# A change to a kernel

A Trainium2 kernel in raw Bass. Each change is traced through the code before it is run; then its result is given, and at the end why.

## The inputs

From the reference program:

~~~python
kernel_name = 'mk_flamingo_gated_d4_seqx_r8_2e169e'
~~~

The reference program's inputs, by name, type and shape:

~~~text
x: float32 [16, 56, 256]
ctx_2048: float32 [16, 1500, 256]
mask_BxSxS2_ff0: float32 [16, 56, 1500]
mask_1xSxS2_ff0: float32 [1, 56, 1500]
g_xattn: float32 [4]
g_ffn: float32 [4]
L0_ffn_w_gate_up: float32 [1408, 256]
L0_ffn_w_down: float32 [256, 704]
L1_xattn_Wq: float32 [256, 256]
L1_xattn_Wg: float32 [256, 256]
L1_xattn_bg: float32 [256]
L1_xattn_Wkv: float32 [512, 256]
L1_xattn_Wo: float32 [256, 256]
L1_ffn_ln1_w: float32 [256]
L1_ffn_ln2_w: float32 [256]
L1_ffn_Wq: float32 [256, 4096]
L1_ffn_Wk: float32 [256, 512]
L1_ffn_Wv: float32 [256, 512]
L1_ffn_Wo: float32 [4096, 256]
L1_ffn_Wr: float32 [256, 32]
L1_ffn_expert_bias: float32 [32]
L1_ffn_Wg: float32 [32, 256, 128]
L1_ffn_Wu: float32 [32, 256, 128]
L1_ffn_Wd: float32 [32, 128, 256]
L1_ffn_Wsg: float32 [256, 128]
L1_ffn_Wsu: float32 [256, 128]
L1_ffn_Wsd: float32 [128, 256]
L2_xattn_wq: float32 [256, 256]
L2_xattn_bq: float32 [256]
L2_xattn_wk: float32 [256, 256]
L2_xattn_bk: float32 [256]
L2_xattn_wv: float32 [256, 256]
L2_xattn_bv: float32 [256]
L2_xattn_wo: float32 [256, 256]
L2_xattn_bo: float32 [256]
L2_ffn_W_fc: float32 [1024, 256]
L2_ffn_W_proj: float32 [256, 1024]
L3_xattn_Wq: float32 [256, 2048]
L3_xattn_bq: float32 [2048]
L3_xattn_Wk: float32 [256, 512]
L3_xattn_bk: float32 [512]
L3_xattn_Wv: float32 [256, 512]
L3_xattn_bv: float32 [512]
L3_xattn_Wo: float32 [2048, 256]
L3_xattn_qn_w: float32 [128]
L3_xattn_kn_w: float32 [128]
L3_ffn_expert_bias: float32 [8]
L3_ffn_gate_w: float32 [8, 256]
L3_ffn_w1: float32 [8, 128, 256]
L3_ffn_w2: float32 [8, 256, 128]
L3_ffn_w3: float32 [8, 128, 256]
L3_ffn_sw1: float32 [128, 256]
L3_ffn_sw2: float32 [256, 128]
L3_ffn_sw3: float32 [128, 256]
~~~

## The kernel

This version passes the check below. Parts that the changes do not touch are left out, as marked.

~~~python
from contextlib import ExitStack
import numpy as np
import concourse.bass as bass
from concourse import mybir
F32 = mybir.dt.float32
BF16 = mybir.dt.bfloat16
F32R = mybir.dt.float32r
ALU = mybir.AluOpType
ACT = mybir.ActivationFunctionType
AX = mybir.AxisListType
B, SQ, D, SK = 16, 56, 256, 1500
PAIRS = B // 2
SLOT = 64
TOKENS = B * SQ
# ... lines 15 to 17 left out
THIRD = SK // 3
HEADS = 16
ROUND = 12582912.0
# ... lines 21 to 35 left out
    inv = 1.0 / np.float32(10000.0) ** (np.arange(0, 128, 2, dtype=np.float32) / np.float32(128))
# ... lines 37 to 41 left out
class Tally:
    def __init__(self):
        self.n = 0
    def __call__(self):
        self.n += 1
        return self.n
class Stage:
    def __init__(self, nc, ctx, name, sems, kept="", side=None):
        self.nc, self.ctx, self.name, self.side = nc, ctx, name, side
# ... lines 51 to 55 left out
    def sb(self, name, shape, dt=F32):
        return self.ctx.enter_context(self.nc.sbuf_tensor(f"{self.name}_{name}", shape, dt, side=self.side))
    def ps(self, name, shape, dt=F32):
        return self.ctx.enter_context(self.nc.psum_tensor(f"{self.name}_{name}", shape, dt))
# ... lines 60 to 62 left out
        for n, after in zip(nums, nums[1:] + [None]):
# ... lines 64 to 69 left out
    def __init__(self, nc, ctx, name, weights, side=None):
        self.ctx = ctx
        self.st = Stage(nc, ctx, name, "weights_in", side=side)
# ... lines 73 to 95 left out
def every_row(source):
    return source.unsqueeze(0).to_broadcast([128, source.shape[0]])
# ... lines 98 to 115 left out
def spread(col, shape):
    return col.unsqueeze(2).to_broadcast([col.shape[0], col.shape[1], shape])
# ... lines 118 to 123 left out
    def __init__(self, st, i=""):
# ... lines 125 to 135 left out
    v.tensor_scalar(ln.var[:, :], ln.mv[:, 1:2], 1e-5, None, ALU.add).then_inc(s["var_ready"], 1)
# ... lines 137 to 140 left out
def layernorm_vector(v, s, step, ln, x_tile, n=0):
# ... lines 142 to 145 left out
    g.tensor_tensor(ln.rstd[:, :], ln.var[:, :], minus_half[:, 0:1], ALU.pow).then_inc(s["rstd_ready"], 1)
def transpose_pair(pe, out_bank, src, ident):
    pe.transpose(out_bank[:, 0:128], src[:, 0:128], ident)
    return pe.transpose(out_bank[:, 128:256], src[:, 128:256], ident)
def quantise_vector(v, s, step, src, scratch, q, scale, inv):
    v.tensor_reduce(scale, src, AX.X, ALU.max, apply_absolute_value=True).then_inc(s["v"], 1)
    v.wait_ge(s["v"], step())
    v.tensor_scalar(scale, scale, 1.0 / 127.0, 1e-8, ALU.mult, ALU.max).then_inc(s["v"], 1)
    v.wait_ge(s["v"], step())
    v.reciprocal(inv, scale).then_inc(s["v"], 1)
    v.wait_ge(s["v"], step())
    v.tensor_scalar(scratch, src, inv, ROUND, ALU.mult, ALU.add).then_inc(s["v"], 1)
    v.wait_ge(s["v"], step())
    v.tensor_scalar(scratch, scratch, ROUND, 127.0, ALU.subtract, ALU.min).then_inc(s["v"], 1)
    v.wait_ge(s["v"], step())
    v.tensor_scalar(q, scratch, -127.0, None, ALU.max).then_inc(s["q_ready"], 1)
class Banks:
    def __init__(self, st, name, count):
        self.tiles = [st.ps(f"{name}{j}", [128, 512]) for j in range(count)]
        self.filled_sems = [st.sem[f"filled_{name}{j}"] for j in range(count)]
        self.copied_sems = [st.sem[f"copied_{name}{j}"] for j in range(count)]
        self.order = {}
# ... lines 168 to 232 left out
def head_attention(nc, core, kind, w, gate):
    RING = 32
    with ExitStack() as ctx:
        st = Stage(nc, ctx, f"xh{kind}",
                   "stored v here high_done low_done q_high q_low keys_high "
                   "var_ready rstd_ready xn_ready q_ready q_rows neg_max exp_done weighed oT_ready divided added "
                   "ctx_in parts_out values_in0 values_in1 mask_in0 mask_in1 "
                   + bank_sems("s", 4) + " " + bank_sems("t", 3) + " " + bank_sems("o", 1))
        s = st.sem
        sb, tb, ob = Banks(st, "s", 4), Banks(st, "t", 3), Banks(st, "o", 1)
# ... lines 243 to 245 left out
        ctxT = st.sb("ctxT", [128, 2, SK])
# ... lines 247 to 257 left out
        row = st.sb("row", [128, D])
        mask = [st.sb(f"mask{i}", [128, SK if kind == 2 else 2 * THIRD]) for i in range(2 if kind == 2 else 1)]
        if kind == 2:
            keys_high, keys_low = (st.sb(n, [128, 2, SK], F32R) for n in ("keys_high", "keys_low"))
            wkvT_high, wkvT_low = (st.sb(n, [128, 2, 2, D], F32R) for n in ("wkvT_high", "wkvT_low"))
            wqT, woT = st.sb("wqT", [128, 2, D], BF16), st.sb("woT", [128, 2, D], BF16)
# ... lines 264 to 270 stand in the diff
        plan = heads_plan(kind)
        for op, at in plan:
# ... lines 273 to 288 left out
            if op in ("Y", "Y2", "Y3"):
# ... lines 290 to 302 stand in the diff
                    n = 0
                    def load(dst, src):
                        nonlocal n
                        n += 1
                        sy.dma_start(dst, src).then_inc(b["load"], 16)
# ... lines 308 to 334 stand in the diff
                        v.tensor_copy(mask[0][:, 2 * THIRD - SQ:2 * THIRD], c[:, C_ADD0:C_ADD0 + SQ]).then_inc(b["padded"], 1)
# ... lines 336 to 370 stand in the diff
            @block.sync
            def _(sy):
                def context_here(b):
                    if b < B:
                        sy.wait_ge(s["ctx_in"], 16 * (b + 1))
                        sy.sem_inc(s["here"], 1)
# ... lines 377 to 403 left out
            def _(pe):
# ... lines 405 to 424 left out
                def make_values(b, low, high):
                    for i in range(low, high):
                        bank, filled = sb.take(pe, ("v", b, i))
                        for j in range(2):
                            n = 2 * i + j
                            at = slice(n * KC, (n + 1) * KC)
                            parts = [pair for k in range(2) for pair in split_parts(
# ... lines 432 to 519 left out
            def _(v):
# ... lines 521 to 584 left out
                for op, m in plan:
# ... lines 586 to 597 left out
                    elif op == "K":
                        b, h = m
                        for j in range(3):
# ... lines 601 to 603 left out
                            v.scalar_tensor_tensor(out=keys_low[:, h, cols], in0=bank[:, 0:THIRD], scalar=bk_col[:, h:h + 1],
                                                   in1=whole(keys_high[:, h, cols]), op0=ALU.add,
                                                   op1=ALU.subtract).then_inc(copied, 1)
                    elif op == "QB":
                        v.wait_ge(s["q_high"], 2 * m + 2)
                        source = ln.xnT[:, :, :].rearrange("p k (b q) -> p (k b) q", b=2)
                        for h in range(2):
                            high, low = (x[m % 2][:, :, :, h, :].rearrange("p k b q -> p (k b) q") for x in (queries_high, queries_low))
                            v.scalar_tensor_tensor(out=low, in0=source, scalar=c[:, C_PAIR + h:C_PAIR + h + 1], in1=whole(high),
# ... lines 613 to 619 stand in the diff
                            bank, copied = sb.get(v, ("v", m[0], i))
# ... lines 621 to 626 left out
                    elif op == "X":
# ... lines 628 to 648 left out
            def _(a):
                def copy_pair(key, dst, bf=False):
                    bank, copied = sb.get(a, key)
                    src = bank[:, 0:128].bitcast(BF16) if bf else bank[:, 0:D]
# ... lines 653 to 728 left out
        st = Stage(nc, ctx, "xq", "v made var_ready rstd_ready xn_ready w_high w_low squared summed norm_ready scaled "
                                  "q_high q_low stored0 stored1 ctx_in padded mask_in " + bank_sems("s", 4) + " " + bank_sems("t", 4), side="right")
        s = st.sem
        sb, tb = Banks(st, "s", 4), Banks(st, "t", 4)
# ... lines 733 to 740 left out
        wq, bq_all = early.tensors["wq"], early.tensors["bq_all"]
# ... lines 742 to 881 left out
                        a.activation(parts[name][0][:, :, :], early.tensors[name][:, :, :], ACT.Copy).then_inc(s["w_high"], 1)
# ... lines 883 to 913 left out
        to, last = (b + i // 4, 1 - i // 4), (b, i // 4)
# ... lines 915 to 928 left out
        parts = {name: [weights.sb(f"{name}_{part}", [128, 2, 512], F32R) for part in ("high", "low")] for name in ("wk", "wv")}
        ctx_high, ctx_low = (weights.sb(n, [128, 2, SK], F32R) for n in ("ctx_high", "ctx_low"))
        mask = weights.sb("mask", [128, SK])
# ... lines 932 to 934 left out
        st = Stage(nc, ctx, "xg",
                   "made q_in0 q_in1 parts_in0 parts_in1 parts_in2 squared summed norm_ready scaled keys_high "
                   "neg_max exp_done recip p_ready weighed "
                   + bank_sems("s", 4) + " " + bank_sems("t", 3) + " " + bank_sems("o", 1))
        s = st.sem
        sb, tb, ob = Banks(st, "s", 4), Banks(st, "t", 3), Banks(st, "o", 1)
# ... lines 941 to 953 left out
        wo, bk_all = kept.tensors["wo"], kept.tensors["bk_all"]
        bv_col, kn_w = core.column("x3_bv"), core.column("x3_kn")
        plan = grouped_plan()
        for op, at in plan:
# ... lines 958 to 1225 left out
    v.tensor_reduce(scale, src, AX.X, ALU.max, apply_absolute_value=True).then_inc(s["v"], 1)
# ... lines 1227 to 1237 left out
def ffn_int8(nc, core, w, gate):
    INNER, TILES = 704, 8
    WIDE, HALF = 2 * INNER, INNER // 2
    UPS, DOWNS = chunks_of(WIDE), chunks_of(INNER)
    NU, ND = len(UPS), len(DOWNS)
    with ExitStack() as ctx:
        st = Stage(nc, ctx, "f0", "load scaled stored v up_ints down_ints q_ready var_ready rstd_ready xn_ready "
                                  "silu_done hidden most_copied added " + bank_sems("s", 4) + " " + bank_sems("t", 2) + " " + bank_sems("y", 1),
                   kept="up_scales down_scales")
        s = st.sem
        sb, tb, yb = Banks(st, "s", 4), Banks(st, "t", 2), Banks(st, "y", 1)
# ... lines 1249 to 1252 left out
        w_scale, w_inv = st.sb("w_scale", [128, NU + 2]), st.sb("w_inv", [128, NU + 2])
        up_all, down_all = st.sb("up_all", [128, WIDE]), st.sb("down_all", [128, D])
        scale, inv = st.sb("scale", [128, 2 * TILES]), st.sb("inv", [128, 2 * TILES])
        work = st.sb("work", [128, INNER])
        hidden, y = st.sb("hidden", [128, INNER]), st.sb("y", [128, D])
# ... lines 1258 to 1264 left out
            def _(sy):
                sy.dma_start(ups[:, :, :], w["gate_up"].rearrange("(k p) n -> p k n", p=128)).then_inc(s["load"], 16)
                sy.dma_start(downs[:, :, :], w["down"].rearrange("(k p) n -> p k n", p=128)).then_inc(s["load"], 16)
                for i, (first, last, columns, dst, arrived) in enumerate(((0, NU, WIDE, up_all, "up_scales"), (NU, NU + 2, D, down_all, "down_scales"))):
                    cols = slice(128 * first, 128 * first + columns)
                    sy.wait_ge(s["scaled"], i + 1)
                    sy.dma_start(w["scales"][cols].rearrange("(k p) -> p k", p=128), w_scale[:, first:last],
                                 allow_slow_non_contiguous=True).then_inc(s["stored"], 16)
                    sy.wait_ge(s["stored"], 16 * (i + 1))
                    sy.dma_start(dst[:, :], w["scales"][cols].unsqueeze(0).to_broadcast([128, columns])).then_inc(s[arrived], 16)
            @block.vector
            def _(v):
                step = Tally()
                v.wait_ge(s["load"], 32)
                quantise_many(v, s, step, ups[:, :, :], ups_int[:, :, :], w_scale[:, 0:NU], w_inv[:, 0:NU], s["up_ints"])
                quantise_many(v, s, step, downs[:, :, :], downs_int[:, :, :], w_scale[:, NU:NU + 2], w_inv[:, NU:NU + 2],
                              s["down_ints"])
# ... lines 1282 to 1385 left out
                            v.tensor_tensor(hidden[:, :], silu[u % 2][:, :], b_part[u % 2][:, :], ALU.mult).then_inc(s["hidden"], 1)
# ... lines 1387 to 1425 left out
                def _(g):
                    for op, u in plan:
                        if op == "norm":
                            ln = lns[u % 2]
                            layernorm_pool(g, s, ln, core.minus_half, u)
                            g.wait_ge(s["rstd_ready"], u + 1)
# ... lines 1432 to 1439 left out
        u, at = m // tile, m % tile
# ... lines 1441 to 1448 left out
def linear_attention(nc, core, w, gate, ahead):
    HV = D + 1
    PAIR = NKC // 2
    with ExitStack() as ctx:
        st = Stage(nc, ctx, "x1", "load keys_load ones weights_high low_weights high_done low_done var_ready rstd_ready xn_ready exp_q exp_g "
                                  "q_feature g_ready v exp_k cut_k kv_done taken kv_cut gated ctx_in0 ctx_in1 rows_in0 rows_in1 "
                   + bank_sems("s", 3) + " " + bank_sems("o", 4) + " " + bank_sems("t", 1))
        s = st.sem
        sb, ob, tb = Banks(st, "s", 3), Banks(st, "o", 4), Banks(st, "t", 1)
# ... lines 1458 to 1460 left out
        ctxT = [st.sb(f"ctxT{b}", [128, 2, SK]) for b in range(2)]
        ctx_rows = [st.sb(f"ctx_rows{b}", [KC, NKC, HV]) for b in range(2)]
        wqT, wgT, woT = (st.sb(n, [128, 2, D]) for n in ("wqT", "wgT", "woT"))
        wkvT = st.sb("wkvT", [128, 2, 2 * D])
# ... lines 1465 to 1490 left out
        with nc.Block() as block:
# ... lines 1492 to 1597 left out
            def _(v):
# ... lines 1599 to 1635 left out
                def divide(b):
# ... lines 1637 to 1640 left out
                    view = bank[r, 0:272].rearrange("p (h n) -> p h n", h=2)
# ... lines 1642 to 1734 left out
            def _(g):
                for op, m in plan:
                    if op == "L":
                        layernorm_pool(g, s, ln, core.minus_half, m)
                    elif op == "P":
                        g.wait_ge(s["exp_k"], m + 1)
                        g.tensor_scalar(k_exp[m % 4][:, :], k_exp[m % 4][:, :], 1.0, None, ALU.min).then_inc(s["cut_k"], 1)
        st.reset()
# ... lines 1743 to 1760 stand in the diff
        relu, hidden = ([st.sb(f"{n}{i}", [128, HID]) for i in range(2)] for n in ("relu", "hidden"))
        hid_high, hid_low = ([st.sb(f"{n}{i}", [128, HID // 128, 128], F32R) for i in range(2)] for n in ("hid_high", "hid_low"))
        ms, rstd, gated = (st.sb(n, [128, TILES]) for n in ("ms", "h_rstd", "gated"))
# ... lines 1764 to 1814 stand in the diff
                        mm = pe.transpose(view[:, i * 128:(i + 1) * 128], proj[:, k * HID + i * 128:k * HID + (i + 1) * 128],
                                          core.ident_bf[:, :])
                    mm.then_inc(tb.filled_sems[k], 1)
            @block.scalar
            def _(a):
                for i in range(8):
                    j, n = i % 4, i // 4
                    a.wait_ge(sb.filled_sems[j], n + 1)
                    a.activation(fcT[:, :, i * 128:(i + 1) * 128],
                                 sb.tiles[j][:, 0:128].bitcast(BF16).rearrange("p (k n) -> p k n", k=2),
                                 ACT.Copy).then_inc(sb.copied_sems[j], 1)
                for k in range(2):
                    a.wait_ge(tb.filled_sems[k], 1)
                    a.activation(projT[:, :, k * 128:(k + 1) * 128],
                                 tb.tiles[k][:, :].bitcast(BF16).rearrange("p (i n) -> p i n", i=8),
                                 ACT.Copy).then_inc(tb.copied_sems[k], 1)
# ... lines 1831 to 1948 left out
                def _(g):
                    for op, u in plan:
                        if op == "norm":
                            layernorm_pool(g, s, lns[u % 2], core.minus_half, u)
                            g.wait_ge(s["rstd_ready"], u + 1)
                        elif op == "turn":
                            g.wait_ge(s["ms_ready"], u + 1)
                            g.tensor_tensor(rstd[:, u:u + 1], ms[:, u:u + 1], core.minus_half[:, 0:1], ALU.pow).then_inc(s["h_rstd"], 1)
                            g.wait_ge(s["h_rstd"], u + 1)
# ... lines 1958 to 1960 left out
        self.experts, self.k, self.bias, self.normalise = experts, k, bias, normalise
# ... lines 1962 to 1998 left out
def store_weights(sy, s, t, router, dram, before=0):
# ... lines 2000 to 2011 left out
        ahead = [("V", u + 1, 0)] + [("R", u + 1, i) for i in range(9)] if u + 1 < tiles else []
        behind = [("A", u - 1, i) for i in range(4)] if u else []
        late = {n: [(op, u - 1, 0)] for n, op in ((0, "H2"), (1, "H3"), (2, "H1"), (4, "H4"), (7, "H5"))} if u else {}
        early = dict(zip(range(5), [[op] for op in norm(u + 2)] + [[("PT", u + 2, 0)]])) if u + 2 < tiles else {}
# ... lines 2016 to 2021 left out
        ahead = ahead[some:]
# ... lines 2023 to 2030 left out
def transformer_front(nc, core, w, residual, tokT, ahead):
    NH, KV, HD, TILES = 32, 4, 128, 8
    GROUPS = 1 + NH // 4
    with ExitStack() as ctx:
        st = Stage(nc, ctx, "f1a", "made v normed var_ready rstd_ready xn_ready squared ms_ready h_rstd h_ready half_done "
                                   "cos_done swapped turned rope masked exp_done p_ready routed x2_ready tok_ready stored "
                   + bank_sems("s", 4) + " " + bank_sems("t", 3) + " " + bank_sems("a", 1))
        s = st.sem
        sb, tb, ab = Banks(st, "s", 4), Banks(st, "t", 3), Banks(st, "a", 1)
# ... lines 2040 to 2044 left out
        wq, wo, wk, wv, wr, bias_all = (ahead.tensors[k] for k in ("wq", "wo", "wk", "wv", "wr", "bias_all"))
# ... lines 2046 to 2065 left out
            def _(sy):
                ahead.begin(sy)
                ahead.wait(sy)
            @block.vector
            def _(v):
                for tile in probs:
                    v.memset(tile[:, :, :, :], 0.0).then_inc(s["made"], 1)
                v.memset(outT[:, :, :, :], 0.0).then_inc(s["made"], 1)
# ... lines 2074 to 2100 left out
                def _(sy):
                    for u in range(TILES):
                        tb.copied(sy, ("wT", u))
                        store_weights(sy, s, t * TILES + u, router, w["f1_weights"], u)
# ... lines 2105 to 2355 left out
def router_front(nc, core, w, tokT):
    TILES = 8
    with ExitStack() as ctx:
# ... lines 2359 to 2367 left out
            def _(sy):
                sy.dma_start(wr[:, :, :], w["f3_gateT"].rearrange("(k p) n -> p k n", p=128)).then_inc(s["load"], 16)
                sy.dma_start(bias_all[:, :], w["L3_ffn_expert_bias"].unsqueeze(0).to_broadcast([128, 8])).then_inc(s["load"], 16)
                sy.wait_ge(s["load"], 32)
# ... lines 2372 to 2376 left out
        with nc.Fori(0, PAIRS // TILES) as t:
            with nc.Block() as block:
                @block.sync
                def _(sy):
                    for u in range(TILES):
                        tb.copied(sy, ("route", u))
                        store_weights(sy, s, t * TILES + u, router, w["f3_weights"], u)
# ... lines 2384 to 2421 left out
                def _(a):
                    for op, u in plan:
# ... lines 2424 to 2435 left out
                        elif op == "route":
                            if u:
                                a.wait_ge(s["stored"], 16 * u)
                            a.activation(router.weightsT[:, :], bank[0:8, 0:128], ACT.Copy).then_inc(copied, 1)
                @block.gpsimd
                def _(g):
                    for op, u in plan:
                        if op == "norm":
# ... lines 2444 to 2454 stand in the diff
        sums = [[st.ps(f"sum{o}{h}", [128, 512]) for h in range(2)] for o in range(2)]
# ... lines 2456 to 2459 left out
        wgu_high, wgu_low = ([st.sb(f"{n}{i}", [128, 2, 2 * 128], F32R) for i in range(3)] for n in ("wgu_high", "wgu_low"))
        wd_high, wd_low = ([st.sb(f"{n}{i}", [128, D], F32R) for i in range(3)] for n in ("wd_high", "wd_low"))
        tok_high, tok_low = (st.sb(n, [128, 2, TOKENS], F32R) for n in ("tok_high", "tok_low"))
        a_part = [st.sb(f"a_part{i}", [128, HALF]) for i in range(2)]
        b_part = [st.sb(f"b_part{i}", [128, HALF]) for i in range(2)]
# ... lines 2465 to 2470 stand in the diff
            sb.number(("a", n), ("b", n))
        sb.number(*[("y", i) for i in range(PAIRS)])
        def arrived(eng, x):
# ... lines 2474 to 2483 stand in the diff
                        sy.wait_ge(s["wgu_low"], x - RING + 1)
                        sy.wait_ge(s["wd_low"], x - RING + 1)
                        sb.copied(sy, ("b", 2 * (x - RING) + 1))
                    sy.dma_start(wgu[i][:, :, :], wgu_dram[e].rearrange("(k p) n -> p k n", p=128)).then_inc(arrives, 16)
# ... lines 2488 to 2493 stand in the diff
                    x, h = jobs[n]
                    pe.wait_ge(s["wgu_low"], x + 1)
                    half = slice(h * HALF, (h + 1) * HALF)
                    for m, key in enumerate((("a", n), ("b", n))):
                        bank, filled = sb.take(pe, key)
                        cols = slice(m * 128, (m + 1) * 128)
                        pairs = [pair for k in range(2) for pair in split_parts(
                            wgu_high[x % 3][:, k, cols], wgu_low[x % 3][:, k, cols], tok_high[:, k, half], tok_low[:, k, half])]
# ... lines 2502 to 2538 left out
            def _(v):
                def wgu_parts(x):
                    v.wait_ge(s["wgu_high"], x + 1)
                    v.tensor_tensor(wgu_low[x % 3][:, :, :], wgu[x % RING][:, :, :], whole(wgu_high[x % 3][:, :, :]),
                                    ALU.subtract).then_inc(s["wgu_low"], 1)
                def wd_parts(x):
                    v.wait_ge(s["wd_high"], x + 1)
                    v.tensor_tensor(wd_low[x % 3][:, :], wd[x % RING][:, :], whole(wd_high[x % 3][:, :]), ALU.subtract).then_inc(s["wd_low"], 1)
# ... lines 2547 to 2552 stand in the diff
                    v.tensor_tensor(tok_low[:, k, :], token_columns(k), whole(tok_high[:, k, :]), ALU.subtract).then_inc(s["tok_low"], 1)
                wd_parts(0)
                v.memset(yT[:, :, :, :, :], 0.0).then_inc(s["padded"], 1)
                for n, (x, h) in enumerate(jobs):
                    part = slice(h * HALF, (h + 1) * HALF)
# ... lines 2558 to 2563 left out
                    if n >= 2:
                        v.wait_ge(s["act_ready"], n - 1)
                    if scale_gate and x:
                        bank, done = sb.get(v, ("a", n))
                        v.tensor_tensor(a_part[n % 2][:, :], bank[:, 0:HALF], weight[x % RING][:, part], ALU.mult).then_inc(done, 1)
                    bank, done = sb.get(v, ("b", n))
                    if x:
# ... lines 2571 to 2576 stand in the diff
                    v.scalar_tensor_tensor(out=core.x[:, i, :], in0=bank[:, 0:D], scalar=core.gates[:, gate:gate + 1],
                                           in1=core.x[:, i, :], op0=ALU.mult, op1=ALU.add).then_inc(done, 1)
            @block.scalar
            def _(a):
                def wgu_parts(x):
# ... lines 2582 to 2584 left out
                    a.activation(wgu_high[x % 3][:, :, :], wgu[x % RING][:, :, :], ACT.Copy).then_inc(s["wgu_high"], 1)
# ... lines 2586 to 2622 left out
            def _(g):
                for n, (x, h) in enumerate(jobs):
                    g.wait_ge(s["silu_done"], n + 1)
                    sb.copied(g, ("b", n))
                    if n >= 2:
# ... lines 2628 to 2639 stand in the diff
        router_front(nc, core, w, tokT)
        experts(nc, core, "f3b", gate, tokT, None, w["f3_w13T"], w["f3_w2T"], w["f3_weights"], 8, True)
COLUMNS = {"f1_ln1": ("L1_ffn_ln1_w", 2), "f1_ln2": ("L1_ffn_ln2_w", 2),
           "x2_bk": ("L2_xattn_bk", 2), "x2_bv": ("L2_xattn_bv", 2), "x3_bv": ("L3_xattn_bv", 4),
# ... lines 2644 to 2657 left out
def program(nc, A, out, scratch, stages):
    with ExitStack() as ctx:
# ... lines 2660 to 2665 stand in the diff
            s = st.sem
            with nc.Block() as block:
                @block.sync
                def _(sy):
                    sy.dma_start(core.consts[:, :], A["consts"]).then_inc(s["load"], 16)
                    sy.dma_start(core.columns[:, :], A["columns"]).then_inc(s["load"], 16)
                    sy.dma_start(core.gates[:, :], A["gates"]).then_inc(s["load"], 16)
                    sy.dma_start(core.x[:, :, :], A["x"].rearrange("t p n -> p t n")).then_inc(s["load"], 16)
                @block.vector
                def _(v):
                    v.memset(core.minus_half[:, :], -0.5).then_inc(s["made"], 1)
                    v.memset(core.minus_one[:, :], -1.0).then_inc(s["made"], 1)
                @block.scalar
                def _(a):
                    a.wait_ge(s["load"], 64)
                    a.activation(core.ident_bf[:, :], core.consts[:, C_IDENT:C_IDENT + 128], ACT.Copy).then_inc(s["made"], 1)
                    a.activation(core.gates[:, :], core.gates[:, :], ACT.Tanh).then_inc(s["made"], 1)
            st.reset()
        if "x0" in stages:
            head_attention(nc, core, 0, {"ctxT": A["ctxT"], "ctx": A["ctx"]}, 0)
        if "f0" in stages:
            ffn_int8(nc, core, {"gate_up": A["L0_ffn_w_gate_up"], "down": A["L0_ffn_w_down"], "scales": scratch["f0_scales"]}, 4)
        with ExitStack() as after:
            ahead = front_weights(nc, after, A) if "f1" in stages else None
            if "x1" in stages:
# ... lines 2691 to 2708 stand in the diff
            token_moe(nc, core, {**A, **scratch}, 7)
        with ExitStack() as last:
            st = Stage(nc, last, "last", "written")
            with nc.Block() as block:
                @block.sync
                def _(sy):
                    sy.dma_start(out.rearrange("t p n -> p t n"), core.x[:, :, :]).then_inc(st.sem["written"], 16)
                    sy.wait_ge(st.sem["written"], 16)
# ... lines 2717 to 2742 left out
def kernel(**inputs):
# ... lines 2744 to 2747 left out
    A = {k: nc.dram_tensor(k, v.shape, mybir.dt.from_np(v.dtype), kind="ExternalInput").ap() for k, v in arrays.items()}
    scratch = {"f0_scales": nc.dram_tensor("f0_scales", (13 * 128,), F32, kind="Internal").ap(),
               "x2_scales": nc.dram_tensor("x2_scales", (2 * D,), F32, kind="Internal").ap(),
               "f1_weights": nc.dram_tensor("f1_weights", (32, B * SQ), F32, kind="Internal").ap(),
               "f3_weights": nc.dram_tensor("f3_weights", (8, B * SQ), F32, kind="Internal").ap()}
# ... lines 2753 to 2757 left out
~~~

## The check

Each version is built for the chip and then run in the instruction-level simulator with its race detector on. The run must end, and the outputs must be finite and agree with the reference within bounds. A version can fail by a data race, a semaphore race, a deadlock, NaN or inf, wrong values, a read of memory that it has not written, or a refusal by the build. The simulator fills memory that was never written with NaN and refuses most reads of bytes that still belong to an earlier tile. The race detector takes semaphore waits and drains, with what follows from them, as order. Queue order serves between TensorE's matmuls and transposes, except in the row-tile case below; on another engine it does not order a compute instruction's write after an earlier compute instruction's read, whatever the distance. It also counts as data races, when nothing orders them, two engines on one PSUM bank and 32-partition quadrant, reads included; two matmuls from different row tiles of one tiling mode into one bank and quadrant; and two Pool instructions in which different Q7 cores both read or both write the same 16 partitions, the cores being counted from each operand's start partition. A wait on an engine's compute instruction covers its earlier compute instructions. Most reads of SBUF or PSUM bytes last written under another tensor's name are refused, padding included.

## Change 1, to the kernel above

~~~diff
--- before.py
+++ after.py
@@ -264,7 +264,6 @@
             xq = st.sb("xq", [128, D], BF16)
             xqT = st.sb("xqT", [128, 2, 128], BF16)
             scale, inv = st.sb("scale", [128, 1]), st.sb("inv", [128, 1])
-            w_scale = st.sb("w_scale", [128, 4])
             sq_all, so_all = st.sb("sq_all", [128, D]), st.sb("so_all", [128, D])
             bq_all, bo_all, bv_all = st.sb("bq_all", [128, D]), st.sb("bo_all", [128, D]), st.sb("bv_all", [128, D])
             bk_col = core.column("x2_bk")
@@ -290,13 +289,11 @@
                 sb.number(({"Y": "o", "Y2": "oqT", "Y3": "y"}[op], at))
         quantised = {key: n + 1 for n, key in enumerate(key for key in plan if key[0] in ("LE", "Y"))}
         with ExitStack() as setup:
-            before = Stage(nc, setup, f"xw{kind}", "load w_ready padded filled copied q_ready v scales_done w_high low_done")
+            before = Stage(nc, setup, f"xw{kind}", "load ints_in padded filled copied w_high low_done")
             b = before.sem
             if kind == 2:
                 wkvT = setup.enter_context(nc.sbuf_tensor("xh2_wkvT", [128, 2, 2, D], F32))
-                wq_row = setup.enter_context(nc.sbuf_tensor("xh2_wq_row", [128, 2, D], F32))
-                wo_row = setup.enter_context(nc.sbuf_tensor("xh2_wo_row", [128, 2, D], F32))
-                w_int = setup.enter_context(nc.sbuf_tensor("xh2_w_int", [128, D], BF16))
+                w_int = setup.enter_context(nc.sbuf_tensor("xh2_w_int", [128, 2, 2, D], BF16))
             with nc.Block() as block:
                 @block.sync
                 def _(sy):
@@ -308,27 +305,19 @@
                     if kind == 0:
                         sy.dma_start(ctxT[:, :, :], w["ctxT"][0]).then_inc(s["ctx_in"], 16)
                     if kind == 2:
-                        load(wq_row[:, :, :], w["wq"].rearrange("(k p) n -> p k n", p=128))
-                        load(wo_row[:, :, :], w["wo"].rearrange("(k p) n -> p k n", p=128))
-                        sy.wait_ge(b["load"], 16 * n)
-                        sy.sem_inc(b["w_ready"], 1)
+                        sy.dma_start(w_int[:, :, :, :].rearrange("p i k n -> p i (k n)"),
+                                     w["ints"][0:2].rearrange("i p n -> p i n")).then_inc(b["ints_in"], 16)
                         for i, name in enumerate(("wkT", "wvT")):
                             load(wkvT[:, i, :, :], w[name].rearrange("(k p) n -> p k n", p=128))
                         sy.dma_start(ctxT[:, :, :], w["ctxT"][0]).then_inc(s["ctx_in"], 16)
+                        sy.dma_start(sq_all[:, :], every_row(w["scales"][0:D])).then_inc(s["stored"], 16)
+                        sy.dma_start(so_all[:, :], every_row(w["scales"][D:2 * D])).then_inc(s["stored"], 16)
                         load(bq_all[:, :], every_row(w["bq"]))
                         load(bo_all[:, :], every_row(w["bo"]))
                         load(bv_all[:, :], every_row(w["bv"]))
                     sy.wait_ge(b["load"], 16 * n)
-                    if kind == 2:
-                        sy.wait_ge(b["scales_done"], 1)
-                        sy.dma_start(w["scales"].rearrange("(k p) -> p k", p=128), w_scale[:, :],
-                                     allow_slow_non_contiguous=True).then_inc(s["stored"], 16)
-                        sy.wait_ge(s["stored"], 16)
-                        sy.dma_start(sq_all[:, :], every_row(w["scales"][0:D])).then_inc(s["stored"], 16)
-                        sy.dma_start(so_all[:, :], every_row(w["scales"][D:2 * D])).then_inc(s["stored"], 16)
                 @block.vector
                 def _(v):
-                    step = Tally()
                     v.memset(outT[:, :, :], 0.0).then_inc(b["padded"], 1)
                     if kind == 0:
                         v.memset(mask[0][:, 0:2 * THIRD - SQ], 0.0).then_inc(b["padded"], 1)
@@ -336,35 +325,25 @@
                     else:
                         for tile in mask:
                             v.memset(tile[:, :], 0.0).then_inc(b["padded"], 1)
-                        v.wait_ge(b["w_ready"], 1)
-                        for i, (src, k) in enumerate(((wq_row, 0), (wq_row, 1), (wo_row, 0), (wo_row, 1))):
-                            if i:
-                                v.wait_ge(b["filled"], i)
-                            quantise_vector(v, b, step, src[:, k, :], src[:, k, :], w_int[:, :],
-                                            w_scale[:, i:i + 1], inv[:, 0:1])
-                            v.wait_ge(b["q_ready"], i + 1)
-                        v.sem_inc(b["scales_done"], 1)
                         v.wait_ge(b["w_high"], 1)
                         v.tensor_tensor(wkvT_low[:, :, :, :], wkvT[:, :, :, :], whole(wkvT_high[:, :, :, :]),
                                         ALU.subtract).then_inc(b["low_done"], 1)
                 if kind == 2:
                     @block.tensor
                     def _(pe):
-                        view = sb.tiles[0][:, 0:128].bitcast(BF16)
+                        pe.wait_ge(b["ints_in"], 16)
                         for i in range(4):
-                            pe.wait_ge(b["q_ready"], i + 1)
-                            if i:
-                                pe.wait_ge(b["copied"], i)
-                            transpose_pair(pe, view, w_int, core.ident_bf[:, :]).then_inc(b["filled"], 1)
+                            transpose_pair(pe, sb.tiles[i][:, 0:128].bitcast(BF16), w_int[:, i // 2, i % 2, :],
+                                           core.ident_bf[:, :]).then_inc(b["filled"], 1)
                     @block.scalar
                     def _(a):
-                        view = sb.tiles[0][:, 0:128].bitcast(BF16).rearrange("p (k n) -> p k n", k=2)
+                        a.wait_ge(b["load"], 16 * 2)
+                        a.activation(wkvT_high[:, :, :, :], wkvT[:, :, :, :], ACT.Copy).then_inc(b["w_high"], 1)
                         for i in range(4):
+                            view = sb.tiles[i][:, 0:128].bitcast(BF16).rearrange("p (k n) -> p k n", k=2)
                             a.wait_ge(b["filled"], i + 1)
                             a.activation((wqT, woT)[i // 2][:, :, (i % 2) * 128:(i % 2 + 1) * 128], view,
                                          ACT.Copy).then_inc(b["copied"], 1)
-                        a.wait_ge(b["load"], 16 * 7)
-                        a.activation(wkvT_high[:, :, :, :], wkvT[:, :, :, :], ACT.Copy).then_inc(b["w_high"], 1)
             before.reset()
         soft = [st.sb(f"soft{i}", [128, SK]) for i in range(8)]
         with nc.Block() as block:
@@ -613,7 +592,7 @@
                                                    op0=ALU.mult, op1=ALU.subtract).then_inc(s["q_low"], 1)
                     elif op == "Q2":
                         if m == 0:
-                            v.wait_ge(s["stored"], 48)
+                            v.wait_ge(s["stored"], 32)
                         scaled_product(("q", m), sq_all, bq_all, s["q_rows"])
                     elif op == "V":
                         for i in range(m[1] + 1, m[2], 2):
@@ -1743,18 +1722,14 @@
 def ffn_ternary(nc, core, w, gate, ahead):
     HID, GROUP, TILES = 1024, 64, 8
     with ExitStack() as ctx:
-        st = Stage(nc, ctx, "f2", "load v ints var_ready rstd_ready xn_ready x_high turned hidden summed ms_ready "
+        st = Stage(nc, ctx, "f2", "load proj_load v var_ready rstd_ready xn_ready x_high turned hidden summed ms_ready "
                                   "h_rstd " + bank_sems("s", 4) + " " + bank_sems("t", 2) + " " + bank_sems("y", 2))
         s = st.sem
         sb, tb, yb = Banks(st, "s", 4), Banks(st, "t", 2), Banks(st, "y", 2)
         ident = core.consts[:, C_IDENT:C_IDENT + 128]
         lns = [LayernormBuffers(st, i) for i in range(2)]
         NG = 2 * HID // GROUP
-        row = {"fc": st.sb("fc_row", [128, NG, GROUP]), "proj": st.sb("proj_row", [128, NG, GROUP])}
-        short = {k: st.sb(f"{k}_bf", [128, NG, GROUP], BF16) for k in row}
-        tern = {k: st.sb(f"{k}_tern", [128, NG, GROUP], BF16) for k in row}
-        mean, inv = st.sb("mean", [128, NG]), st.sb("inv", [128, NG])
-        mean_bf = st.sb("mean_bf", [128, NG], BF16)
+        tern = {k: st.sb(f"{k}_tern", [128, NG, GROUP], BF16) for k in ("fc", "proj")}
         fcT, projT = st.sb("fcT", [128, 2, HID], F32R), st.sb("projT", [128, HID // 128, D], F32R)
         xn_high, xn_low = ([st.sb(f"{n}{i}", [128, 2, 128], F32R) for i in range(2)] for n in ("xn_high", "xn_low"))
         junk = st.sb("junk", [128, HID])
@@ -1764,51 +1739,25 @@
         with nc.Block() as block:
             @block.sync
             def _(sy):
-                sy.dma_start(row["fc"][:, :, :].rearrange("p g n -> p (g n)").rearrange("p (k n) -> p k n", k=8),
-                             w["fc"].rearrange("(k p) n -> p k n", p=128)).then_inc(s["load"], 16)
-                sy.dma_start(row["proj"][:, :, :].rearrange("p g n -> p (g n)").rearrange("p (k n) -> p k n", k=2),
-                             w["proj"].rearrange("(k p) n -> p k n", p=128)).then_inc(s["load"], 16)
+                for i, (k, arrives) in enumerate((("fc", "load"), ("proj", "proj_load"))):
+                    sy.dma_start(tern[k][:, :, :].rearrange("p g n -> p (g n)").rearrange("p (c n) -> p c n", n=512),
+                                 w["ternary"][2 + 4 * i:6 + 4 * i].rearrange("c p n -> p c n")).then_inc(s[arrives], 16)
                 if ahead is not None:
                     ahead.begin(sy)
-                sy.wait_ge(s["load"], 32)
-            @block.vector
-            def _(v):
-                step = Tally()
-                v.wait_ge(s["load"], 32)
-                for k in ("fc", "proj"):
-                    f, h = row[k][:, :, :], short[k][:, :, :]
-                    v.tensor_copy(h, f).then_inc(s["v"], 1)
-                    v.wait_ge(s["v"], step())
-                    v.tensor_reduce(mean[:, :], h, AX.X, ALU.add, apply_absolute_value=True).then_inc(s["v"], 1)
-                    v.wait_ge(s["v"], step())
-                    v.tensor_scalar(mean_bf[:, :], mean[:, :], 1.0 / GROUP, None, ALU.mult).then_inc(s["v"], 1)
-                    v.wait_ge(s["v"], step())
-                    v.tensor_scalar(mean_bf[:, :], mean_bf[:, :], 1e-8, None, ALU.max).then_inc(s["v"], 1)
-                    v.wait_ge(s["v"], step())
-                    v.reciprocal(inv[:, :], mean_bf[:, :]).then_inc(s["v"], 1)
-                    v.wait_ge(s["v"], step())
-                    v.tensor_tensor(h, h, spread(inv[:, :], GROUP), ALU.mult).then_inc(s["v"], 1)
-                    v.wait_ge(s["v"], step())
-                    v.tensor_scalar(f, h, ROUND, None, ALU.add).then_inc(s["v"], 1)
-                    v.wait_ge(s["v"], step())
-                    v.tensor_scalar(f, f, ROUND, 1.0, ALU.subtract, ALU.min).then_inc(s["v"], 1)
-                    v.wait_ge(s["v"], step())
-                    v.tensor_scalar(f, f, -1.0, None, ALU.max).then_inc(s["v"], 1)
-                    v.wait_ge(s["v"], step())
-                    v.tensor_tensor(tern[k][:, :, :], f, spread(mean_bf[:, :], GROUP), ALU.mult).then_inc(s["ints"], 1)
-                    v.wait_ge(s["ints"], 1 if k == "fc" else 2)
+                sy.wait_ge(s["load"], 16)
+                sy.wait_ge(s["proj_load"], 16)
             @block.tensor
             def _(pe):
                 fc = tern["fc"][:, :, :].rearrange("p g n -> p (g n)")
                 proj = tern["proj"][:, :, :].rearrange("p g n -> p (g n)")
-                pe.wait_ge(s["ints"], 1)
+                pe.wait_ge(s["load"], 16)
                 for i in range(8):
                     j, n = i % 4, i // 4
                     if n:
                         pe.wait_ge(sb.copied_sems[j], n)
                     transpose_pair(pe, sb.tiles[j][:, 0:128].bitcast(BF16), fc[:, i * D:(i + 1) * D],
                                    core.ident_bf[:, :]).then_inc(sb.filled_sems[j], 1)
-                pe.wait_ge(s["ints"], 2)
+                pe.wait_ge(s["proj_load"], 16)
                 for k in range(2):
                     view = tb.tiles[k][:, :].bitcast(BF16)
                     for i in range(8):
@@ -2444,11 +2393,13 @@
                             layernorm_pool(g, s, lns[u % 2], core.minus_half, u)
                             g.wait_ge(s["rstd_ready"], u + 1)
             st.reset()
-def experts(nc, core, name, gate, tokT, residual, wgu_dram, wd_dram, weights_dram, count, scale_gate):
+def experts(nc, core, name, gate, tokT, residual, wgu_dram, wd_dram, weights_dram, count, scale_gate, later=None):
     HALF = TOKENS // 2
     RING, LAG = 6, 2
+    INTS, CHUNKS, GROUP = 2, 10, 64
     with ExitStack() as ctx:
-        st = Stage(nc, ctx, name, "tok_high tok_low padded wgu_high wgu_low wd_high wd_low silu_done act_ready act_high act_low "
+        st = Stage(nc, ctx, name, "later_in0 later_in1 later_v later_ready later_out0 later_out1 later_scales tok_high tok_low padded wgu_high wgu_low wd_high wd_low "
+                                  "silu_done act_ready act_high act_low "
                                   "down_done summed drained " + bank_sems("s", 4) + " " + " ".join(f"weights_in{i}" for i in range(RING)))
         s = st.sem
         sb = Banks(st, "s", 4)
@@ -2465,6 +2416,12 @@
         act = [st.sb(f"act{i}", [128, HALF]) for i in range(2)]
         act_high, act_low = ([st.sb(f"{n}{i}", [128, HALF], F32R) for i in range(2)] for n in ("act_high", "act_low"))
         yT = st.sb("yT", [128, 2, PAIRS, 2, SLOT])
+        if later is not None:
+            later_row = [st.sb(f"later_row{i}", [128, 512]) for i in range(2)]
+            later_short = st.sb("later_short", [128, 512], BF16)
+            later_done = [st.sb(f"later_done{i}", [128, 512], BF16) for i in range(2)]
+            later_scale, later_inv = st.sb("later_scale", [128, 2 * INTS]), st.sb("later_inv", [128, 8])
+            later_mean, later_mean_bf = st.sb("later_mean", [128, 8]), st.sb("later_mean_bf", [128, 8], BF16)
         order = [count] + list(range(count))
         jobs = [(x, h) for x in range(count + 1) for h in range(2)]
         for n in range(len(jobs)):
@@ -2474,10 +2431,39 @@
             eng.wait_ge(s[f"weights_in{x % RING}"], 16 * sum(2 if e == 0 else 3 for e in range(x % RING, x + 1, RING)))
         def token_columns(k):
             return tokT[:, k, :, :, :].rearrange("p t b q -> p (t b q)")
+        def later_piece(n):
+            return ((n - 4) // 6, (n - 4) % 6 // 2) if later is not None and 4 <= n < 4 + 6 * CHUNKS and n % 2 == 0 else (None, None)
         with nc.Block() as block:
             @block.sync
             def _(sy):
+                def later_load(t):
+                    if t < INTS:
+                        src = w_later[("wq", "wo")[t]].rearrange("(k p) n -> p k n", p=128)
+                        dst = later_row[t % 2][:, :].rearrange("p (k n) -> p k n", k=2)
+                    elif t < INTS + 4:
+                        at = 2 * (t - INTS)
+                        src = w_later["fc"].rearrange("(k p) n -> p k n", p=128)[:, at:at + 2, :]
+                        dst = later_row[t % 2][:, :].rearrange("p (k n) -> p k n", k=2)
+                    else:
+                        k, at = divmod(t - INTS - 4, 2)
+                        src = w_later["proj"].rearrange("(k p) n -> p k n", p=128)[:, k, at * 512:(at + 1) * 512]
+                        dst = later_row[t % 2][:, :]
+                    sy.dma_start(dst, src).then_inc(s[f"later_in{t % 2}"], 16)
+                def later_store(t):
+                    sy.wait_ge(s["later_ready"], t + 1)
+                    sy.dma_start(later["made"][t], later_done[t % 2][:, :]).then_inc(s[f"later_out{t % 2}"], 16)
+                    if t == INTS - 1:
+                        sy.dma_start(later["scales"].rearrange("(k p) -> p k", p=128), later_scale[:, :],
+                                     allow_slow_non_contiguous=True).then_inc(s["later_scales"], 16)
+                    if t + 2 < CHUNKS:
+                        later_load(t + 2)
+                w_later = later
                 for x, e in enumerate(order):
+                    if later is not None and x == 2:
+                        later_load(0)
+                        later_load(1)
+                    if later is not None and x >= 11 and (x - 11) % 3 == 0:
+                        later_store((x - 11) // 3)
                     i = x % RING
                     arrives = s[f"weights_in{i}"]
                     if x >= RING:
@@ -2488,6 +2474,12 @@
                     sy.dma_start(wd[i][:, :], wd_dram[e]).then_inc(arrives, 16)
                     if x:
                         sy.dma_start(weight[i][:, :], weights_dram[e:e + 1, :].to_broadcast([128, TOKENS])).then_inc(arrives, 16)
+                if later is not None:
+                    for t in range((len(order) - 12) // 3 + 1, CHUNKS):
+                        later_store(t)
+                    for i in range(2):
+                        sy.wait_ge(s[f"later_out{i}"], 16 * (CHUNKS // 2))
+                    sy.wait_ge(s["later_scales"], 16)
             @block.tensor
             def _(pe):
                 def up(n):
@@ -2547,6 +2539,41 @@
                 def act_parts(n):
                     v.wait_ge(s["act_high"], n + 1)
                     v.tensor_tensor(act_low[n % 2][:, :], act[n % 2][:, :], whole(act_high[n % 2][:, :]), ALU.subtract).then_inc(s["act_low"], 1)
+                step = Tally()
+                def settled(mm):
+                    mm.then_inc(s["later_v"], 1)
+                    v.wait_ge(s["later_v"], step())
+                def integers(t, piece):
+                    f, q = (x[t % 2][:, :].rearrange("p (k n) -> p k n", k=2) for x in (later_row, later_done))
+                    cols = slice(2 * t, 2 * t + 2)
+                    if piece == 0:
+                        v.wait_ge(s[f"later_in{t % 2}"], 16 * (t // 2 + 1))
+                        settled(v.tensor_reduce(later_scale[:, cols], f, AX.X, ALU.max, apply_absolute_value=True))
+                        settled(v.tensor_scalar(later_scale[:, cols], later_scale[:, cols], 1.0 / 127.0, 1e-8, ALU.mult, ALU.max))
+                        settled(v.reciprocal(later_inv[:, 0:2], later_scale[:, cols]))
+                    elif piece == 1:
+                        for k in range(2):
+                            settled(v.tensor_scalar(f[:, k, :], f[:, k, :], later_inv[:, k:k + 1], ROUND, ALU.mult, ALU.add))
+                    else:
+                        settled(v.tensor_scalar(f, f, ROUND, 127.0, ALU.subtract, ALU.min))
+                        v.tensor_scalar(q, f, -127.0, None, ALU.max).then_inc(s["later_ready"], 1)
+                def ternary(t, piece):
+                    f, h, q = (x[:, :].rearrange("p (g n) -> p g n", n=GROUP) for x in (later_row[t % 2], later_short, later_done[t % 2]))
+                    if piece == 0:
+                        v.wait_ge(s[f"later_in{t % 2}"], 16 * (t // 2 + 1))
+                        settled(v.tensor_copy(h, f))
+                        settled(v.tensor_reduce(later_mean[:, :], h, AX.X, ALU.add, apply_absolute_value=True))
+                        settled(v.tensor_scalar(later_mean_bf[:, :], later_mean[:, :], 1.0 / GROUP, None, ALU.mult))
+                    elif piece == 1:
+                        settled(v.tensor_scalar(later_mean_bf[:, :], later_mean_bf[:, :], 1e-8, None, ALU.max))
+                        settled(v.reciprocal(later_inv[:, :], later_mean_bf[:, :]))
+                        settled(v.tensor_tensor(h, h, spread(later_inv[:, :], GROUP), ALU.mult))
+                        settled(v.tensor_scalar(f, h, ROUND, None, ALU.add))
+                    else:
+                        settled(v.tensor_scalar(f, f, ROUND, 1.0, ALU.subtract, ALU.min))
+                        settled(v.tensor_scalar(f, f, -1.0, None, ALU.max))
+                        v.wait_ge(s[f"later_out{t % 2}"], 16 * (t // 2))
+                        v.tensor_tensor(q, f, spread(later_mean_bf[:, :], GROUP), ALU.mult).then_inc(s["later_ready"], 1)
                 wgu_parts(0)
                 for k in range(2):
                     v.wait_ge(s["tok_high"], k + 1)
@@ -2571,6 +2598,9 @@
                         v.tensor_tensor(b_part[n % 2][:, :], bank[:, 0:HALF], weight[x % RING][:, part], ALU.mult).then_inc(done, 1)
                     else:
                         v.tensor_copy(b_part[n % 2][:, :], bank[:, 0:HALF]).then_inc(done, 1)
+                    t, piece = later_piece(n)
+                    if t is not None:
+                        (integers if t < INTS else ternary)(t, piece)
                 act_parts(len(jobs) - 1)
                 for i in range(PAIRS):
                     bank, done = sb.get(v, ("y", i))
@@ -2628,12 +2658,12 @@
                         g.wait_ge(s["act_low"], n - 1)
                     g.tensor_tensor(act[n % 2][:, :], a_part[n % 2][:, :], b_part[n % 2][:, :], ALU.mult).then_inc(s["act_ready"], 1)
         st.reset()
-def transformer_moe(nc, core, w, gate, ahead):
+def transformer_moe(nc, core, w, gate, ahead, later):
     with ExitStack() as ctx:
         residual = ctx.enter_context(nc.sbuf_tensor("f1_residual", [128, PAIRS, D], F32))
         tokT = ctx.enter_context(nc.sbuf_tensor("f1_tokT", [128, 2, PAIRS, 2, SQ], F32))
         transformer_front(nc, core, w, residual, tokT, ahead)
-        experts(nc, core, "f1b", gate, tokT, residual, w["f1_wgu"], w["f1_wd"], w["f1_weights"], 32, False)
+        experts(nc, core, "f1b", gate, tokT, residual, w["f1_wgu"], w["f1_wd"], w["f1_weights"], 32, False, later)
 def token_moe(nc, core, w, gate):
     with ExitStack() as ctx:
         tokT = ctx.enter_context(nc.sbuf_tensor("f3_tokT", [128, 2, PAIRS, 2, SQ], F32))
@@ -2660,6 +2690,8 @@
         def sb(name, shape, dt=F32):
             return ctx.enter_context(nc.sbuf_tensor(name, shape, dt))
         core = Core(sb)
+        later = {"wq": A["L2_xattn_wq"], "wo": A["L2_xattn_wo"], "fc": A["L2_ffn_W_fc"], "proj": A["L2_ffn_W_proj"],
+                 "scales": scratch["x2_scales"], "made": nc.dram_tensor("later_made", (10, 128, 512), BF16, kind="Internal").ap()}
         parts = nc.dram_tensor("ctx_parts", (2, B, 128, 2, SK), F32, kind="Internal").ap()
         with ExitStack() as first:
             st = Stage(nc, first, "first", "load made")
@@ -2691,18 +2723,18 @@
                 linear_attention(nc, core, {"ctxT": A["ctxT"], "ctx": A["ctx"], "WqT": A["x1_WqT"], "WgT": A["x1_WgT"], "bg": A["L1_xattn_bg"],
                                             "WkvT": A["x1_WkvT"], "WoT": A["x1_WoT"]}, 1, ahead)
             if "f1" in stages:
-                transformer_moe(nc, core, {**A, **scratch}, 5, ahead)
+                transformer_moe(nc, core, {**A, **scratch}, 5, ahead, later)
                 ahead.end()
         if "x2" in stages:
-            head_attention(nc, core, 2, {"parts": parts, "ctxT": A["ctxT"], "mask": A["mask_BxSxS2_ff0"], "bv": A["L2_xattn_bv"], "wq": A["L2_xattn_wq"],
-                                          "wkT": A["x2_wkT"], "wvT": A["x2_wvT"], "wo": A["L2_xattn_wo"],
+            head_attention(nc, core, 2, {"parts": parts, "ctxT": A["ctxT"], "mask": A["mask_BxSxS2_ff0"], "bv": A["L2_xattn_bv"], "ints": later["made"],
+                                          "wkT": A["x2_wkT"], "wvT": A["x2_wvT"],
                                           "bq": A["L2_xattn_bq"], "bo": A["L2_xattn_bo"], "scales": scratch["x2_scales"]}, 2)
         with ExitStack() as after:
             kept = kept_weights(nc, after, A) if "x3" in stages else None
             before = after.enter_context(ExitStack())
             early = early_weights(nc, before, A) if "x3" in stages else None
             if "f2" in stages:
-                ffn_ternary(nc, core, {"fc": A["L2_ffn_W_fc"], "proj": A["L2_ffn_W_proj"]}, 6, early)
+                ffn_ternary(nc, core, {"ternary": later["made"]}, 6, early)
             if "x3" in stages:
                 grouped_attention(nc, core, {"parts": parts, "mask": A["mask_1xSxS2_ff0"]}, 3, early, kept)
         if "f3" in stages:
~~~

### Trace

1. The diff, in order.
 - `head_attention` drops `w_scale`. Stage `before` becomes "load ints_in padded filled copied w_high low_done". `w_int` grows to [128,2,2,256] BF16.
 - Its sync block loads `w_int` on `ints_in`, `wkT`, `wvT`, `bq`, `bo`, `bv` on `load`, `ctxT` on `ctx_in`, and `sq_all`/`so_all` on `stored`. The vector quantisation goes.
 - PE uses `sb.tiles[0..3]`. ScalarE waits `load` for `16 * 2`, and the split moves ahead of the copies.
 - Q2's wait on `stored` goes from 48 to 32.
 - `ffn_ternary` loads `tern` from DRAM on `load` and `proj_load`; its vector block goes.
 - `experts` gains seven semaphores, `later_*` tiles, sync loads and stores, and vector pieces.
 - `transformer_moe` and `program` pass `later`, with `made` a (10,128,512) BF16 DRAM tensor.

2. `w_int`: the destination viewed as p i (k n) is [128,2,512], and `w["ints"][0:2]` rearranged is [128,2,512]. PE waits `ints_in` 16, the only increment of that semaphore. Transposes i=0..3 read `w_int[:, i // 2, i % 2, :]`, i.e. wq k0, wq k1, wo k0, wo k1. Each goes to its own bank 0..3, and ScalarE waits `filled` i+1 before reading bank i. One bank per i removes the need for the old `copied` wait. This part is ordered.

3. Does `load` tell ScalarE that `wkvT` has arrived? For kind 2 the printed sync lines issue, on `load`, wkT (i=0), wvT (i=1), then bq, bo and bv. Each adds 16, so the total is 80. No `wait_ge` stands between them; the only one is `sy.wait_ge(b["load"], 16 * n)` with n=5, after all of them are issued. ScalarE does `a.wait_ge(b["load"], 16 * 2)` and then reads all of `wkvT`.

4. Can 32 be reached by anything but wkT and wvT? The three bias loads are issued with nothing waiting on the first two. The Trainium skill's DMA page says that a HWDGE DMA runs on up to 16 engines which finish independently, that completion is not FIFO per issuing engine, and that when two DMAs in flight share a semaphore the later one's increments can fill the count. Suppose wkT gives 16, wvT gives 10 and bq gives 6: the count is 32 while six engines' shares of wvT are missing. The following activation would then read `wkvT` bytes not yet landed. Nothing else orders that read: the moved activation now comes before the waits on `filled`, and those only follow `ints_in`.

5. Did the former code have this? It waited for `16 * 7`, with 2+2+3=7 loads, hence the full total. Its earlier threshold, 32 for the two row loads, was taken by sync before it issued the rest. The removed `sy.wait_ge(b["load"], 16 * n)` was the line that kept those apart. The new threshold 32 of 80 is intermediate, and five different DMAs can meet it. The suspicion stands.

6. `stored`: sq and so give 32 and Q2 waits 32, the full count of the printed increments. The reads of `scratch` scales come after the f1 stage, whose sync waits `later_scales` 16 before its block ends. Closed by that line.

7. `experts`, loads and rows: order has 33 entries and jobs 66. Pieces of t fall at n=4+6t, 6+6t, 8+6t; t=0 is 4, 6, 8, t=5 is 34, 36, 38, t=9 is 58, 60, 62. Stores come at x=11,14,...,32 for t=0..7, and the tail range is 21//3+1=8 to 9. Load t+2 follows `later_ready` t+1, which the last reader of row t%2 raises. Vector waits `later_in{t%2}` for 16·(t//2+1), with one load in flight per semaphore.

8. Does sync hang at x=11+3t? It needs `later_ready` t+1 from job 8+6t, which uses weights x=4+3t, already issued. Vector needs load t+2 at job 16+6t, x=8+3t. Sync's iteration 10+3t only needs b of job 9+6t, so it reaches iteration 11+3t in time. For t=7, x=32 needs job 50, and vector wants load 9 at job 58. No cycle.

9. `later_done`: t=0,1 write each for the first time, and t≥2 waits `later_out{t%2}` for 16·(t//2): t=2 waits 16, t=9 waits 64. The final sync waits are 80 each. `later_mean_bf` is read by the unsettled last op of t and rewritten in piece 0 of t+1, behind two `settled` waits on later vector instructions, which cover it. `later_short`, `later_inv` and `later_scale` uses are each settled.

10. Values: fc chunk c holds k=2c and 2c+1, at flat columns 512c; proj chunk 2k+at lies at 1024k+512at. `tern` takes `[2:6]` and `[6:10]` with c at 512c, the same order. Groups of 64 stay inside rows. Scale columns 0..3 match (k p) of the 512 scales. `ffn_ternary` waits separate semaphores for its two loads, 16 each, both full counts.

11. Space: the experts stage grows by 4096+1024+2048+16+32+32+16=7264 bytes per partition. The widths held by `ahead` and `core` are in lines left out, so no total can be formed. Operands are SBUF tiles on VectorE and plain DMAs without a cast, all legal.

12. Weighing: the `later` machinery closes, its riskiest access being `later_done`, held by the `later_out` wait. The intermediate wait of 32 on a semaphore with five DMAs in flight does not close. It is present on every schedule as a wait that several different increments can meet, and the possible stale read of `wkvT` follows from it. Expected is a semaphore race report in the x2 setup block.

Verdict before the run: it fails with a semaphore race (chance of passing: 6 in 100).

### Result

The version failed with a semaphore race.

~~~text
SemaphoreRace: Activation (I-22538) waits for semaphore $221 xw2_load >= 32, which can be met by SP (I-22508) (incremented it to 16), SP (I-22509) (incremented it to 32) and also by SP (I-22514) (incremented it to 64), SP (I-22515) (incremented it to 80): on hardware the wait may pass after either.
~~~

## Trying a fix

Steps 3 to 5 found it. Activation's `xw2_load >= 32` counts the SP loads of `wkT` and `wvT` (16, 32), yet later SP loads reaching 64 and 80, `bo` and `bv`, can also meet it. The `wkvT` pair needs its own semaphore, waited for in full.

~~~diff
--- before.py
+++ after.py
@@ -290,5 +290,5 @@
         quantised = {key: n + 1 for n, key in enumerate(key for key in plan if key[0] in ("LE", "Y"))}
         with ExitStack() as setup:
-            before = Stage(nc, setup, f"xw{kind}", "load ints_in padded filled copied w_high low_done")
+            before = Stage(nc, setup, f"xw{kind}", "load wkv_in ints_in padded filled copied w_high low_done")
             b = before.sem
             if kind == 2:
@@ -309,5 +309,5 @@
                                      w["ints"][0:2].rearrange("i p n -> p i n")).then_inc(b["ints_in"], 16)
                         for i, name in enumerate(("wkT", "wvT")):
-                            load(wkvT[:, i, :, :], w[name].rearrange("(k p) n -> p k n", p=128))
+                            sy.dma_start(wkvT[:, i, :, :], w[name].rearrange("(k p) n -> p k n", p=128)).then_inc(b["wkv_in"], 16)
                         sy.dma_start(ctxT[:, :, :], w["ctxT"][0]).then_inc(s["ctx_in"], 16)
                         sy.dma_start(sq_all[:, :], every_row(w["scales"][0:D])).then_inc(s["stored"], 16)
@@ -338,5 +338,5 @@
                     @block.scalar
                     def _(a):
-                        a.wait_ge(b["load"], 16 * 2)
+                        a.wait_ge(b["wkv_in"], 16 * 2)
                         a.activation(wkvT_high[:, :, :, :], wkvT[:, :, :, :], ACT.Copy).then_inc(b["w_high"], 1)
                         for i in range(4):
~~~

Only the two `wkvT` loads raise `wkv_in`, so 32 is its full count and both halves have landed before the split. `n` falls from 5 to 3, and sync still waits for all three biases on `load`. The stage takes one more semaphore and no memory. The other new waits name full counts or one load in flight. What remains is a second fault in left-out lines, hidden by the early stop, or a semaphore limit. Chance of passing: 87 in 100.

The patched version passed the check.

The pass confirms that `wkv_in`, raised only by the `wkT` and `wvT` loads, closes the race; the patched version was not run on a chip. It cures the fault. The split waits for both halves and for no bias load, and nothing of the change is given up. The hidden second fault and the semaphore limit that the forecast feared did not appear in this run. No printed line shows another place to mend.

## Why change 1 failed

The Trainium skill's page "DMA: Bandwidth & Descriptors" supplies the rule: completion is not FIFO per issuing engine, and two DMAs in flight on one semaphore can fill each other's count. Before the change, ScalarE waited for all 7 loads, and sync's wait after the two row loads held the later ones back. By the same page a chip could be harmed: the split could read `wkvT` bytes not yet written (not run).

The trace in hindsight. Steps 3 to 5 decided it and hold. Step 8 has a false detail. It says that iteration 10+3t "only needs b of job 9+6t"; the code there also waits for `wgu_low` and `wd_low` to reach `x - RING + 1`, which is 5+3t. Some of the lines that place those vector pieces are left out, so its "No cycle" rested partly on them. The patched version keeps the `later` code and passed, which settles, for the build and the simulator, the deadlock doubt of step 8 and the space doubt that step 11 left open.

To carry over. When a wait moves to an intermediate count on a DMA semaphore, list every DMA that may be in flight on it. An increment that the wait does not count is safe only when it is ordered after the wait, or after the increments that the wait counts. Where neither holds, wait for the full total, or give the counted DMAs a semaphore of their own and wait for its full count.
